# Attention, two gated convolution layers and linear attention over a 64×64 map

A Trainium2 kernel in Tile, and a series of changes to it. Each change is traced through the code, then its result is given.

The kernel keeps the activation `X` (512 channels by 4096 pixels, fp32) in SBUF through four layers. Softmax attention runs without a maximum first, and `okay` sends it to `_attention_general` when a sum leaves its bounds. Two gated layers then run depthwise convolutions as TensorE matmuls over shifted planes that pass through DRAM tiles, and a linear attention layer ends the kernel. VectorE and ScalarE empty the PSUM accumulators, and matmuls issued through `pc.matmul` are kept in program order. Tiles come from tagged pools, so each tag's slot count and the tracked accesses to every tile order the work.

## The inputs

The reference program's inputs, by name, type and shape:

~~~text
x: float32 [1, 512, 64, 64]
L0_conv_wq: float32 [512, 512]
L0_conv_wk: float32 [512, 512]
L0_conv_wv: float32 [512, 512]
L0_conv_wo: float32 [512, 512]
L1_conv_w_in: float32 [1024, 512]
L1_conv_b_in: float32 [1024]
L1_conv_dw_w: float32 [896, 1, 7, 7]
L1_conv_dw_b: float32 [896]
L1_conv_pw0_w: float32 [256, 128]
L1_conv_pw0_b: float32 [256]
L1_conv_pw1_w: float32 [512, 256]
L1_conv_pw1_b: float32 [512]
L1_conv_w_out: float32 [512, 512]
L1_conv_b_out: float32 [512]
L2_conv_w_in: float32 [1024, 512]
L2_conv_b_in: float32 [1024]
L2_conv_dw_w: float32 [896, 1, 7, 7]
L2_conv_dw_b: float32 [896]
L2_conv_pw0_w: float32 [256, 128]
L2_conv_pw0_b: float32 [256]
L2_conv_pw1_w: float32 [512, 256]
L2_conv_pw1_b: float32 [512]
L2_conv_w_out: float32 [512, 512]
L2_conv_b_out: float32 [512]
L3_conv_w_qkv: float32 [768, 512, 1, 1]
L3_conv_s_qkv: float32 [768]
L3_conv_b_qkv: float32 [768]
L3_conv_w_dw: float32 [768, 1, 5, 5]
L3_conv_s_dw: float32 [768]
L3_conv_b_dw: float32 [768]
L3_conv_w_pw: float32 [768]
L3_conv_s_pw: float32 [768]
L3_conv_b_pw: float32 [768]
L3_conv_g_norm: float32 [512]
L3_conv_bt_norm: float32 [512]
L3_conv_w_proj: float32 [512, 512, 1, 1]
L3_conv_s_proj: float32 [512]
L3_conv_b_proj: float32 [512]
~~~

## The kernel

This version passes the check below.

~~~python
import math
from contextlib import ExitStack
import concourse.bass as bass
import concourse.tile as tile
from concourse import mybir
from concourse.bass import ts
from concourse.masks import make_identity
from concourse._compat import with_exitstack
FP = mybir.dt.float32
AF = mybir.ActivationFunctionType
ALU = mybir.AluOpType
AX = mybir.AxisListType
PSUM = bass.MemoryType.PSUM
P = 128
C = 512
NC = C // P
H = W = 64
N = H * W
BLK = 512
NB = N // BLK
ROWS = BLK // W
HEADS = 8
D = C // HEADS
GROUP = 16
GN_EPS = 1e-5
KS = 7
NDW = 7
KS3 = 5
NQKV = 6
L3_EPS = 1e-5
_VECS = []
for _l in ("L1", "L2"):
    _VECS += [
        (f"{_l}_conv_b_in", 8),
        (f"{_l}_conv_dw_b", 7),
        (f"{_l}_conv_pw0_b", 2),
        (f"{_l}_conv_pw1_b", 4),
        (f"{_l}_conv_b_out", 4),
    ]
for _v in ("s_qkv", "b_qkv", "s_dw", "b_dw", "w_pw", "s_pw", "b_pw"):
    _VECS.append((f"L3_conv_{_v}", 6))
for _v in ("g_norm", "bt_norm", "s_proj", "b_proj"):
    _VECS.append((f"L3_conv_{_v}", 4))
_VEC_AT, _at = {}, 0
for _v, _n in _VECS:
    _VEC_AT[_v] = (_at, _n)
    _at += _n
NVEC = _at
class _Form:
    def __init__(self, phy, phx, jy, by, bx, oy, ox):
        self.phy, self.phx, self.jy, self.by, self.bx, self.oy, self.ox = (
            phy, phx, jy, by, bx, oy, ox,
        )
        self.planes = phy * phx
        self.ch = 32 // self.planes
        self.rows, self.w = H // phy, W // phx
        self.half = self.rows // 2
        self.fh, self.fw = self.rows + jy * by - 1, self.w + bx - 1
        self.plane = self.fh * self.fw
        self.n = self.half * self.w
        self.rounds = BLK // self.n
        self.nr = 16 // self.ch
FORM = _Form(2, 4, 2, 2, 3, (-1, -2), (-1, -1, -1, -1))
FORM3 = _Form(4, 4, 2, 1, 2, (0, 0, -1, -1), (0, 0, -1, -1))
def _group_params(nc, small, psum, stats, gmask):
    mv = small.tile([P, NC, 2], FP, tag="gn_mv", name="gn_mv")
    for c in range(NC):
        nc.vector.bn_aggr(mv[:, c, :], stats[:, c, :, :].rearrange("p b s -> p (b s)"))
    ps = psum.tile([P, BLK], FP, tag="mm", name="gn_ps")
    nc.tensor.matmul(ps[:, 0:NC], gmask, mv[:, :, 0], start=True, stop=True)
    mean = small.tile([P, NC], FP, tag="gn_mean", name="gn_mean")
    nc.vector.tensor_copy(mean, ps[:, 0:NC])
    d = small.tile([P, NC], FP, tag="gn_d", name="gn_d")
    nc.vector.tensor_sub(d, mv[:, :, 0], mean)
    nc.vector.tensor_mul(d, d, d)
    nc.vector.tensor_add(d, d, mv[:, :, 1])
    ps = psum.tile([P, BLK], FP, tag="mm", name="gn_ps")
    nc.tensor.matmul(ps[:, 0:NC], gmask, d, start=True, stop=True)
    a = small.tile([P, NC], FP, tag="gn_a", name="gn_a")
    nc.vector.tensor_scalar(a, ps[:, 0:NC], GN_EPS, None, ALU.add)
    s = small.tile([P, NC], FP, tag="gn_s", name="gn_s")
    nc.scalar.activation(s, a, AF.Sqrt)
    r = small.tile([P, NC], FP, tag="gn_r", name="gn_r")
    nc.vector.reciprocal(r, s)
    t = small.tile([P, NC], FP, tag="gn_t", name="gn_t")
    nc.vector.tensor_mul(t, r, r)
    nc.vector.tensor_mul(t, t, a)
    nc.vector.tensor_scalar(t, t, -0.5, 1.5, ALU.mult, ALU.add)
    nc.vector.tensor_mul(r, r, t)
    return mean, r
@with_exitstack
def trunk_kernel(ctx: ExitStack, tc: tile.TileContext, a: dict, out: bass.AP):
    nc = tc.nc
    base = ctx.enter_context(tc.tile_pool(name="base", bufs=1))
    small = ctx.enter_context(tc.tile_pool(name="small", bufs=1))
    X = base.tile([P, NC, N], FP, tag="X", name="X")
    for b in range(NB):
        for c in range(NC):
            eng = nc.sync if c % 2 == 0 else nc.scalar
            eng.dma_start(out=X[:, c, ts(b, BLK)], in_=a["x"][c, :, ts(b, BLK)])
    vec = base.tile([P, NVEC], FP, tag="vec", name="vec")
    nc.gpsimd.dma_start(out=vec, in_=a["vecs"])
    def vcol(name, i):
        at, n = _VEC_AT[name]
        return vec[:, at + i : at + i + 1]
    def vall(name):
        at, n = _VEC_AT[name]
        return vec[:, at : at + n]
    ident = base.tile([P, P], FP, tag="ident", name="ident")
    make_identity(nc, ident)
    gmask = base.tile([P, P], FP, tag="gmask", name="gmask")
    nc.gpsimd.memset(gmask, 1.0 / GROUP)
    for cm, step, first in ((1, -GROUP, 0), (-1, GROUP, GROUP - 1)):
        nc.gpsimd.affine_select(
            out=gmask,
            in_=gmask,
            compare_op=ALU.is_ge,
            fill=0.0,
            base=first,
            pattern=[[step, P // GROUP], [0, GROUP]],
            channel_multiplier=cm,
        )
    neg2 = base.tile([D, 1], FP, tag="neg2", name="neg2")
    nc.vector.memset(neg2, -2.0)
    def new_stats():
        return small.tile([P, NC, NB, 6], FP, tag="stats", name="stats")
    dram = ctx.enter_context(tc.tile_pool(name="dram", bufs=1, space=bass.MemoryType.DRAM))
    F = [dram.tile([P, FORM.planes, FORM.plane], FP, tag=f"F{i}", name=f"F{i}") for i in range(NDW)]
    F3 = [
        dram.tile([P, FORM3.planes, FORM3.plane], FP, tag=f"G{i}", name=f"G{i}")
        for i in range(NQKV)
    ]
    stats = _attention(tc, a, X, vcol, ident, gmask, neg2, small, new_stats)
    stats = _gated_convs(tc, a, X, vcol, gmask, small, new_stats, stats, F)
    _linear_attention(tc, a, X, vcol, vall, ident, gmask, small, stats, F3, out)
def _attention_general(tc, a, X, O, ident, neg2):
    nc = tc.nc
    scale = D ** -0.5
    gain_in = 1.0 / math.sqrt(C)
    KR = 97
    NT = N // P
    QT = BLK // P
    with tc.tile_pool(name="att1", bufs=1) as p1, tc.tile_pool(
        name="att2", bufs=2
    ) as p2, tc.tile_pool(name="pt", bufs=4) as ptp, tc.tile_pool(
        name="ps_s", bufs=4, space=PSUM
    ) as ps_s, tc.tile_pool(name="ps_av", bufs=2, space=PSUM) as ps_av, tc.tile_pool(
        name="ps_mm", bufs=2, space=PSUM
    ) as ps_mm:
        qa = p1.tile([KR, N], FP, tag="qa", name="qa")
        ka = p1.tile([KR, N], FP, tag="ka", name="ka")
        nc.gpsimd.memset(qa[64:96, :], 0.0)
        nc.gpsimd.memset(qa[64:65, :], 1.0)
        nc.gpsimd.memset(ka[64:96, :], 0.0)
        nc.gpsimd.memset(ka[96:97, :], 1.0)
        V = p1.tile([P, NT, 3 * D], FP, tag="V", name="V")
        nc.gpsimd.memset(V[:, :, D : 2 * D], 1.0)
        def project(h):
            w = p1.tile([P, NC, P], FP, tag="wqk", name=f"wqk{h}")
            nc.sync.dma_start(out=w, in_=a["L0_wqk"][h])
            for b in range(NB):
                cols = ts(b, BLK)
                ps = ps_mm.tile([P, BLK], FP, tag="mm", name="ps_qk")
                for c in range(NC):
                    nc.tensor.matmul(
                        ps, w[:, c, :], X[:, c, cols], start=(c == 0), stop=(c == NC - 1)
                    )
                nc.scalar.activation(qa[0:D, cols], ps[0:D, :], AF.Copy, scale=2 * scale * gain_in)
                nc.vector.tensor_scalar(ka[0:D, cols], ps[D:P, :], gain_in, None, ALU.mult)
                sq = p2.tile([D, BLK], FP, tag="sq", name="sq")
                nc.scalar.activation(sq, qa[0:D, cols], AF.Square)
                psa = ps_mm.tile([P, BLK], FP, tag="mm", name="ps_a")
                nc.tensor.matmul(psa[0:1, :], neg2, sq, start=True, stop=True)
                nc.vector.tensor_copy(qa[96:97, cols], psa[0:1, :])
                nc.scalar.copy(ka[64:65, cols], psa[0:1, :])
        def values(pair):
            w = p1.tile([P, NC, P], FP, tag="wv", name=f"wv{pair}")
            nc.sync.dma_start(out=w, in_=a["L0_wv"][pair])
            for g in range(NT // QT):
                ps = ps_mm.tile([P, BLK], FP, tag="mm", name="ps_v")
                for i in range(QT):
                    for c in range(NC):
                        nc.tensor.matmul(
                            ps[:, ts(i, P)],
                            X[:, c, ts(g * QT + i, P)],
                            w[:, c, :],
                            start=(c == 0),
                            stop=(c == NC - 1),
                        )
                psv = ps.rearrange("p (i d) -> p i d", i=QT)
                vs = V[:, ts(g, QT), :]
                nc.scalar.activation(vs[:, :, 0:D], psv[:, :, 0:D], AF.Copy, scale=gain_in)
                nc.vector.tensor_scalar(
                    vs[:, :, 2 * D : 3 * D], psv[:, :, D:P], gain_in, None, ALU.mult
                )
        def largest(b):
            psm = ps_mm.tile([P, BLK], FP, tag="mm", name="ps_m")
            for i in range(QT):
                t = b * QT + i
                mx = p2.tile([P, NB], FP, tag="mx", name="mx")
                for j in range(NB):
                    ps = ps_s.tile([P, BLK], FP, tag="s", name="ps_s1")
                    nc.tensor.matmul(
                        ps, qa[:, ts(t, P)], ka[:, ts(j, BLK)], start=True, stop=True
                    )
                    nc.vector.tensor_reduce(mx[:, j : j + 1], ps, AX.X, ALU.max)
                m = p2.tile([P, 1], FP, tag="m", name="m")
                nc.vector.tensor_reduce(m, mx, AX.X, ALU.max)
                nc.tensor.matmul(psm[0:1, ts(i, P)], m, ident, start=True, stop=True)
            row = qa[96:97, ts(b, BLK)]
            nc.vector.tensor_sub(row, row, psm[0:1, :])
        def attend(h, b):
            pair, odd = divmod(h, 2)
            cols = ts(b, BLK)
            av = ps_av.tile([P, BLK], FP, tag="av", name="av")
            pts = {}
            def score(t):
                ps = ps_s.tile([P, BLK], FP, tag="s", name="ps_s2")
                nc.tensor.matmul(ps, ka[:, ts(t, P)], qa[:, cols], start=True, stop=True)
                pts[t] = ptp.tile([P, BLK], FP, tag="pt", name="pt")
                nc.scalar.activation(pts[t], ps, AF.Exp)
            ahead = 2
            for t in range(NT + ahead):
                if t < NT:
                    score(t)
                if t >= ahead:
                    u = t - ahead
                    nc.tensor.matmul(
                        av,
                        V[:, u, odd * D : odd * D + P],
                        pts.pop(u),
                        start=(u == 0),
                        stop=(u == NT - 1),
                    )
            mine, ones = (slice(D, P), slice(0, D)) if odd else (slice(0, D), slice(D, P))
            rd = p2.tile([P, BLK], FP, tag="rd", name="rd")
            nc.vector.reciprocal(rd[mine, :], av[ones, :])
            nc.vector.tensor_mul(O[pair][mine, cols], av[mine, :], rd[mine, :])
        for h in range(HEADS):
            if h % 2 == 0:
                values(h // 2)
            project(h)
            largest(0)
            for b in range(NB):
                if b + 1 < NB:
                    largest(b + 1)
                attend(h, b)
def _normalize(tc, X, gmask, small, psum, new_stats):
    nc = tc.nc
    st = new_stats()
    for b in range(NB):
        for c in range(NC):
            nc.vector.bn_stats(st[:, c, b, :], X[:, c, ts(b, BLK)])
    mean, rstd = _group_params(nc, small, psum, st, gmask)
    for b in range(NB):
        for c in range(NC):
            xs = X[:, c, ts(b, BLK)]
            nc.vector.tensor_scalar(
                xs, xs, mean[:, c : c + 1], rstd[:, c : c + 1], ALU.subtract, ALU.mult
            )
SUM_LOW, SUM_HIGH = 1e-20, 1e30
def _attention_pairs(tc, a, X, QO, gmask, small, new_stats, okay):
    nc = tc.nc
    scale = D ** -0.5
    gain_in = 1.0 / math.sqrt(C)
    NT = N // P
    QT = BLK // P
    AHEAD = 2
    with tc.tile_pool(name="att1", bufs=1) as p1, tc.tile_pool(
        name="att2", bufs=2
    ) as p2, tc.tile_pool(name="att3", bufs=3) as p3, tc.tile_pool(name="pt", bufs=5) as ptp, tc.tile_pool(
        name="ps_s", bufs=3, space=PSUM
    ) as ps_s, tc.tile_pool(name="ps_av", bufs=1, space=PSUM) as ps_av:
        class _Halves:
            def tile(self, shape, dtype, tag, name):
                return ps_s.tile([P, 2 * BLK], FP, tag="s", name=name)[:, 0:BLK]
        ps_mm = _Halves()
        _normalize(tc, X, gmask, small, ps_mm, new_stats)
        halves = p1.tile([P, 2], FP, tag="halves", name="halves")
        nc.vector.memset(halves, 0.0)
        nc.vector.memset(halves[0:D, 0:1], -2.0)
        nc.vector.memset(halves[D:P, 1:2], -2.0)
        ones = p1.tile([P, D], FP, tag="ones", name="ones")
        nc.vector.memset(ones, 1.0)
        good = p1.tile([P, BLK], FP, tag="good", name="good")
        nc.vector.memset(good, 1.0)
        K = p1.tile([P, N], FP, tag="K", name="K")
        V = p1.tile([P, NT, P], FP, tag="V", name="V")
        A = p1.tile([P, NT, 2], FP, tag="A", name="A")
        def project(pair):
            w = p1.tile([P, 3, NC, P], FP, tag="wqkv", name=f"wqkv{pair}")
            nc.sync.dma_start(out=w, in_=a["L0_wqkv"][pair])
            Q = QO[pair]
            psa = ps_mm.tile([P, BLK], FP, tag="mm", name="ps_a")
            for b in range(NB):
                cols = ts(b, BLK)
                for n in range(2):
                    ps = ps_s.tile([P, 2 * BLK], FP, tag="s", name="ps_qk")[:, 0:BLK]
                    for c in range(NC):
                        nc.tensor.matmul(
                            ps, w[:, n, c, :], X[:, c, cols], start=(c == 0), stop=(c == NC - 1)
                        )
                    if n == 0:
                        nc.scalar.activation(Q[:, cols], ps, AF.Copy, scale=2 * scale * gain_in)
                    else:
                        nc.vector.tensor_scalar(K[:, cols], ps, gain_in, None, ALU.mult)
                sq = p3.tile([P, BLK], FP, tag="row", name="sq")
                nc.scalar.activation(sq, Q[:, cols], AF.Square)
                ps = ps_s.tile([P, 2 * BLK], FP, tag="s", name="ps_v")[:, 0:BLK]
                for i in range(QT):
                    for c in range(NC):
                        nc.tensor.matmul(
                            ps[:, ts(i, P)],
                            X[:, c, ts(b * QT + i, P)],
                            w[:, 2, c, :],
                            start=(c == 0),
                            stop=(c == NC - 1),
                        )
                nc.vector.tensor_scalar(
                    V[:, ts(b, QT), :].rearrange("p t d -> p (t d)"), ps, gain_in, None, ALU.mult
                )
                for i in range(QT):
                    t = b * QT + i
                    nc.tensor.matmul(
                        psa[:, 2 * t : 2 * t + 2], sq[:, ts(i, P)], halves, start=True, stop=True
                    )
            nc.vector.tensor_copy(A.rearrange("p t h -> p (t h)"), psa[:, 0 : 2 * NT])
        def scores(pair, b, t):
            cols = ts(b, BLK)
            ps = ps_s.tile([P, 2 * BLK], FP, tag="s", name="ps_s")
            pt = ptp.tile([P, 2 * BLK], FP, tag="pt", name="pt")
            for half in range(2):
                for h in range(2):
                    rows = slice(h * D, (h + 1) * D)
                    nc.tensor.matmul(
                        ps[ts(half, D), ts(h, BLK)],
                        K[rows, t * P + half * D : t * P + (half + 1) * D],
                        QO[pair][rows, cols],
                        start=True,
                        stop=True,
                    )
            for h in range(2):
                nc.scalar.activation(
                    pt[:, ts(h, BLK)], ps[:, ts(h, BLK)], AF.Exp, bias=A[:, t, h : h + 1]
                )
            return pt
        def values(av, t, pt):
            for half in range(2):
                keys = slice(half * D, (half + 1) * D)
                for h in range(2):
                    rows = slice(h * D, (h + 1) * D)
                    nc.tensor.matmul(
                        av[half][rows, :], V[keys, t, rows], pt[keys, ts(h, BLK)],
                        start=(t == 0), stop=(t == NT - 1),
                    )
        def close(pair, b, av, acc):
            ps = ps_mm.tile([P, BLK], FP, tag="mm", name="ps_d")
            for h in range(2):
                nc.tensor.matmul(
                    ps[h * D : (h + 1) * D, :], ones, acc[:, ts(h, BLK)], start=True, stop=True
                )
            rd = p3.tile([P, BLK], FP, tag="row", name="rd")
            nc.vector.reciprocal(rd, ps)
            nc.vector.tensor_mul(QO[pair][:, ts(b, BLK)], av, rd)
            nc.vector.scalar_tensor_tensor(
                good, rd, 1.0 / SUM_HIGH, good, ALU.is_ge, ALU.mult
            )
            nc.vector.scalar_tensor_tensor(good, rd, 1.0 / SUM_LOW, good, ALU.is_le, ALU.mult)
        for pair in range(HEADS // 2):
            project(pair)
            done = None
            for b in range(NB):
                av = [
                    ps_av.tile([P, BLK], FP, tag=f"av{i}", name=f"av{i}") for i in range(2)
                ]
                acc = p2.tile([P, 2 * BLK], FP, tag="acc", name="acc")
                pts = {}
                for t in range(NT + AHEAD):
                    if t < NT:
                        pts[t] = scores(pair, b, t)
                    if t == AHEAD + 1 and done is not None:
                        close(*done)
                    if t >= AHEAD:
                        u = t - AHEAD
                        pt = pts.pop(u)
                        values(av, u, pt)
                        if u == 0:
                            first = pt
                        elif u == 1:
                            nc.vector.tensor_add(acc, first, pt)
                        else:
                            nc.vector.tensor_add(acc, acc, pt)
                avs = p3.tile([P, BLK], FP, tag="row", name="avs")
                nc.scalar.copy(avs, av[0])
                nc.vector.tensor_add(avs, avs, av[1])
                done = (pair, b, avs, acc)
            close(*done)
        one = p1.tile([P, 1], FP, tag="one", name="one")
        nc.vector.tensor_reduce(one, good, AX.X, ALU.min)
        ps = ps_mm.tile([P, BLK], FP, tag="mm", name="ps_ok")
        nc.tensor.matmul(ps[0:1, 0:1], one, ones[:, 0:1], start=True, stop=True)
        nc.vector.tensor_scalar(okay, ps[0:1, 0:1], float(P), None, ALU.is_ge)
def _attention(tc, a, X, vcol, ident, gmask, neg2, small, new_stats):
    nc = tc.nc
    gain_out = 1.0 / math.sqrt(C)
    opool = tc.alloc_tile_pool(name="opool", bufs=1, side="right")
    O = [opool.tile([P, N], FP, tag=f"O{i}", name=f"O{i}") for i in range(NC)]
    okay = small.tile([1, 1], mybir.dt.int32, tag="okay", name="okay")
    _attention_pairs(tc, a, X, O, gmask, small, new_stats, okay)
    found = nc.values_load(okay[0:1, 0:1])
    with tc.If(found < 1):
        _attention_general(tc, a, X, O, ident, neg2)
    stats = new_stats()
    with tc.tile_pool(name="wo", bufs=1, side="right") as wop, tc.tile_pool(
        name="xin", bufs=2, side="right"
    ) as xinp, tc.tile_pool(name="ps_o", bufs=4, space=PSUM) as ps_o:
        wo = wop.tile([P, NC, C], FP, tag="wo", name="wo")
        nc.scalar.dma_start(out=wo, in_=a["L0_wo"])
        for b in range(NB):
            cols = ts(b, BLK)
            xin = xinp.tile([P, NC, BLK], FP, tag="xin", name="xin")
            for c in range(NC):
                nc.sync.dma_start(out=xin[:, c, :], in_=a["x"][c, :, cols])
            for o in range(NC):
                ps = ps_o.tile([P, BLK], FP, tag="o", name="ps_o")
                for c in range(NC):
                    nc.tensor.matmul(
                        ps, wo[:, c, ts(o, P)], O[c][:, cols], start=(c == 0), stop=(c == NC - 1)
                    )
                nc.vector.scalar_tensor_tensor(
                    X[:, o, cols], ps, gain_out, xin[:, o, :], ALU.mult, ALU.add
                )
                nc.vector.bn_stats(stats[:, o, b, :], X[:, o, cols])
    opool.release()
    return stats
class _PlaneConv:
    def __init__(self, ctx, tc, form, F, psum, nl, bufs):
        nc = self.nc = tc.nc
        self.tc, self.f, self.F, self.psum, self.nl = tc, form, F, psum, nl
        f = form
        sp = ctx.enter_context(tc.tile_pool(name="pcv", bufs=1))
        self.sp3 = ctx.enter_context(tc.tile_pool(name="pcs", bufs=bufs))
        self.pair = 2 if f.n < 256 else 1
        self.out = {}
        for oy in sorted(set(f.oy)):
            for ox in sorted(set(f.ox)):
                for i in range(4 // len(set(f.oy)) // len(set(f.ox))):
                    t = sp.tile(
                        [P, self.pair, f.fh, f.fw], FP, tag=f"o{oy}{ox}{i}", name="plane"
                    )
                    nc.gpsimd.memset(t, 0.0)
                    self.out.setdefault((oy, ox), []).append(t)
        self.turned = sp.tile([P, f.n // 32, f.planes, 32], FP, tag="turned", name="turned")
    def matmul(self, *args, **kw):
        self.tc.keep_in_program_order(self.nc.tensor.matmul(*args, **kw))
    def pixels(self, x, k):
        f = self.f
        py, px = divmod(k * self.pair, f.phx)
        v = x.rearrange("p (r y w x) -> p y x r w", r=f.rows, y=f.phy, x=f.phx)
        return v[:, py, px : px + self.pair, :, :]
    def take(self, i, k, fill):
        f = self.f
        py, px = divmod(k * self.pair, f.phx)
        oy, ox = f.oy[py], f.ox[px]
        ring = self.out[oy, ox]
        t = ring.pop(0)
        ring.append(t)
        inner = t[:, :, -oy : -oy + f.rows, -ox : -ox + f.w]
        fill(inner)
        self.nc.scalar.dma_start(
            out=self.F[i][:, k * self.pair : (k + 1) * self.pair, :],
            in_=t.rearrange("p n r w -> p n (r w)"),
        )
    def load(self, i, hf, wT, r):
        nc, f = self.nc, self.f
        nl = self.nl
        w = self.sp3.tile([P, nl, 4, f.by * f.bx, 32], FP, tag="T", name="T")
        nc.sync.dma_start(
            out=w.rearrange("p r g b m -> p r (g b m)"),
            in_=wT[i, r : r + nl].rearrange("r p x -> p r x"),
        )
        run = (f.half + f.by - 1) * f.fw
        S = self.sp3.tile([P, nl, 4, run], FP, tag="S", name="S")
        F = self.F[i]
        chan = f.planes * f.plane
        for j in range(4):
            rho, jy = divmod(j, f.jy)
            src = bass.AP(
                F.tensor,
                F.offset
                + (rho * f.nr + r) * 4 * f.ch * chan
                + (hf * f.half + jy * f.by) * f.fw,
                [[f.plane, 32], [f.ch * chan, 4 * nl], [1, run]],
            )
            nc.sync.dma_start(out=S[ts(j, 32)].rearrange("p r g n -> p (r g) n"), in_=src)
        return w, S
    def conv(self, i, hf, wT, finish, dst):
        nc, f = self.nc, self.f
        for r0 in range(0, f.nr, f.rounds):
            ps = [self.psum.tile([P, BLK], FP, tag="mm", name="ps_cv") for _ in range(2)]
            for r in range(r0, r0 + f.rounds):
                if r % self.nl == 0:
                    w, S = self.load(i, hf, wT, r)
                for b in range(f.by * f.bx):
                    by, bx = divmod(b, f.bx)
                    for rho in range(2):
                        rows = ts(rho, 64)
                        for g in range(4):
                            self.matmul(
                                ps[rho][ts(g, 32), ts(r - r0, f.n)].rearrange(
                                    "p (r w) -> p r w", w=f.w
                                ),
                                w[rows, r % self.nl, g, b, :],
                                S[rows, r % self.nl, g, :].rearrange(
                                    "p (r w) -> p r w", w=f.fw
                                )[:, by : by + f.half, bx : bx + f.w],
                                start=(b == 0),
                                stop=(b == f.by * f.bx - 1),
                            )
            for rho in range(2):
                c0 = (rho * f.nr + r0) * f.ch
                nc.vector.transpose(
                    self.turned[:, :, :, c0 : c0 + f.rounds * f.ch].rearrange(
                        "p b l (r c) -> p r b l c", c=f.ch
                    ),
                    ps[rho].rearrange(
                        "p (r b l c) -> p r b l c", r=f.rounds, l=f.planes, c=f.ch
                    ),
                )
            if r0 == 0:
                yield
        nb = f.n // 32
        for q in range(4):
            if f.phy == 4:
                out = dst[q].rearrange("p (r w x) -> p x r w", w=f.w, x=f.phx)
                turned = self.turned[:, :, ts(q, f.phx), :]
            else:
                out = dst[q].rearrange("p (r y w x) -> p y x r w", y=f.phy, w=f.w, x=f.phx)
                turned = self.turned[:, ts(q, nb // 4), :, :]
            nc.vector.transpose(out, turned.rearrange("p b l c -> p l b c"))
            finish(dst[q])
        yield
@with_exitstack
def _gated_convs(ctx, tc, a, X, vcol, gmask, small, new_stats, stats, F):
    nc = tc.nc
    wp = ctx.enter_context(tc.tile_pool(name="cw", bufs=1))
    w2p = ctx.enter_context(tc.tile_pool(name="cw2", bufs=6))
    tmp = ctx.enter_context(tc.tile_pool(name="ctmp", bufs=8))
    hp = ctx.enter_context(tc.tile_pool(name="ch", bufs=24))
    ps_mm = ctx.enter_context(tc.tile_pool(name="ps_mm", bufs=4, space=PSUM))
    ps_cv = ctx.enter_context(tc.tile_pool(name="ps_cv", bufs=4, space=PSUM))
    pc = _PlaneConv(ctx, tc, FORM, F, ps_cv, 1, 4)
    for layer in ("L1", "L2"):
        pre = f"{layer}_conv_"
        pw0 = wp.tile([P, 256], FP, tag="pw0", name=f"pw0_{layer}")
        nc.sync.dma_start(out=pw0, in_=a[f"{layer}_pw0"])
        pw1 = wp.tile([P, 2, 512], FP, tag="pw1", name=f"pw1_{layer}")
        nc.sync.dma_start(out=pw1, in_=a[f"{layer}_pw1"])
        def weights(name, i):
            t = w2p.tile([P, NC, P], FP, tag="w", name=f"{name}_{layer}")
            nc.sync.dma_start(out=t, in_=a[f"{layer}_{name}"][i])
            return t
        w_gate = wp.tile([P, NC, P], FP, tag="w_gate", name=f"w_gate_{layer}")
        nc.sync.dma_start(out=w_gate, in_=a[f"{layer}_w_in"][0])
        w_in = [weights("w_in", 1 + i) for i in range(4)]
        mean, rstd = _group_params(nc, small, ps_mm, stats, gmask)
        stats = new_stats()
        def normal(view, shape):
            xn = []
            for c in range(NC):
                t = tmp.tile([P, BLK], FP, tag="tmp", name="xn")
                nc.vector.tensor_scalar(
                    shape(t), view(X[:, c, :]), mean[:, c : c + 1], rstd[:, c : c + 1],
                    ALU.subtract, ALU.mult,
                )
                xn.append(t)
            return xn
        def product(w, hs):
            ps = ps_mm.tile([P, BLK], FP, tag="mm", name="ps")
            for c, h in enumerate(hs):
                pc.matmul(ps, w(c), h, start=(c == 0), stop=(c == len(hs) - 1))
            return ps
        def fused(chunks, k):
            xn = normal(
                lambda x: pc.pixels(x, k)[:, 0],
                lambda t: t.rearrange("p (r w) -> p r w", w=FORM.w),
            )
            for i in chunks:
                ps = product(lambda c: w_in[i][:, c, :], xn)
                pc.take(
                    i, k,
                    lambda dst: nc.scalar.activation(
                        dst[:, 0], ps.rearrange("p (r w) -> p r w", w=FORM.w), AF.Identity,
                        bias=vcol(pre + "b_in", 1 + i),
                    ),
                )
                if k == 7 and len(w_in) < NDW:
                    w_in.append(weights("w_in", 1 + len(w_in)))
        H0, H1, H2 = {}, {}, {}
        def finish(i, hf, d, qs):
            for q in qs:
                if i == 0:
                    xn = normal(lambda x: x[:, ts(4 * hf + q, BLK)], lambda t: t)
                    ps = product(lambda c: w_gate[:, c, :], xn)
                    bias = vcol(pre + "b_in", 0)
                    H0[q] = d[q]
                elif i < 3:
                    o = i - 1
                    ps = product(lambda c: pw0[:, ts(o, P)], [H0[q]])
                    bias = vcol(pre + "pw0_b", o)
                    H1[o, q] = d[q]
                else:
                    o = i - 3
                    ps = product(lambda c: pw1[:, c, ts(o, P)], [H1[0, q], H1[1, q]])
                    bias = vcol(pre + "pw1_b", o)
                    H2[o, q] = d[q]
                nc.vector.scalar_tensor_tensor(d[q], ps, bias, d[q], ALU.add, ALU.mult)
        def project(b, h2):
            for o in range(NC):
                ps = product(lambda c: w_out[o][:, c, :], h2)
                xs = X[:, o, ts(b, BLK)]
                nc.vector.scalar_tensor_tensor(
                    xs, ps, vcol(pre + "b_out", o), xs, ALU.add, ALU.add
                )
                nc.vector.bn_stats(stats[:, o, b, :], xs)
        made = [(chunks, k) for chunks in ((0, 1), (2, 3), (4, 5), (6,)) for k in range(8)]
        def fill(n):
            for _ in range(n):
                if made:
                    fused(*made.pop(0))
        fill(10)
        then = {0: (2, 2), 1: (2, 2), 2: (2, 2), 3: (3, 3), 4: (2, 2)}
        units = [(i, hf) for hf in range(2) for i in range(NDW)]
        last = None
        w_out = []
        waiting = []
        for k, (i, hf) in enumerate(units):
            d = [hp.tile([P, BLK], FP, tag="h", name=f"h{i}") for _ in range(4)]
            def bias(t):
                nc.scalar.activation(t, t, AF.Identity, bias=vcol(pre + "dw_b", i))
            for part, _ in enumerate(pc.conv(i, hf, a[f"{layer}_T"], bias, d)):
                if last:
                    finish(*last, (2 * part, 2 * part + 1))
                fill(then.get(k, (0, 0))[part])
                if part == 0 and waiting and k > NDW:
                    project(*waiting.pop(0))
            if last and last[0] == NDW - 1:
                waiting = [(4 * last[1] + q, [H2[o, q] for o in range(NC)]) for q in range(4)]
            if k == 5:
                w_out = [weights("w_out", o) for o in range(NC)]
            last = (i, hf, d)
        assert not made
        finish(*last, range(4))
        for q in range(4):
            project(4 + q, [H2[o, q] for o in range(NC)])
    return stats
@with_exitstack
def _linear_attention(ctx, tc, a, X, vcol, vall, ident, gmask, small, stats, F, out):
    nc = tc.nc
    pre = "L3_conv_"
    f = FORM3
    QT = BLK // P
    vcs = 1.0 / N
    lq = ctx.enter_context(tc.tile_pool(name="lq", bufs=1))
    w_proj = lq.tile([P, NC, C], FP, tag="w_proj", name="w_proj")
    nc.scalar.dma_start(out=w_proj, in_=a["L3_w_proj"])
    ksum = small.tile([P, NC, NB], FP, tag="ksum", name="ksum")
    def blocks(x):
        return x.rearrange("p (h r y w) -> p h y r w", h=2, r=f.half, y=f.phy)
    def plane_row(pool, i, hf, py):
        t = pool.tile([P, f.phx, f.half, f.fw], FP, tag="row", name="row")
        at = (hf * f.half - f.oy[py]) * f.fw
        nc.sync.dma_start(
            out=t.rearrange("p x r w -> p x (r w)"),
            in_=F[i][:, py * f.phx : (py + 1) * f.phx, at : at + f.half * f.fw],
        )
        return t
    def positive(dst, t, add):
        d = dst.rearrange("p (r w x) -> p x r w", r=f.half, x=f.phx)
        for x in range(f.phx):
            if x and f.ox[x] == f.ox[x - 1]:
                continue
            n = sum(o == f.ox[x] for o in f.ox)
            nc.vector.tensor_scalar(
                d[:, x : x + n], t[:, x : x + n, :, -f.ox[x] : -f.ox[x] + f.w],
                0.0, add, ALU.max, ALU.add,
            )
    with ExitStack() as st:
        wp = st.enter_context(tc.tile_pool(name="lw", bufs=1))
        w2p = st.enter_context(tc.tile_pool(name="lw2", bufs=4))
        tmp = st.enter_context(tc.tile_pool(name="ltmp", bufs=7))
        rowp = st.enter_context(tc.tile_pool(name="lrow", bufs=2))
        kvp = st.enter_context(tc.tile_pool(name="kv", bufs=33))
        ps_vk = st.enter_context(tc.tile_pool(name="ps_vk", bufs=1, space=PSUM))
        ps_mm = st.enter_context(tc.tile_pool(name="ps_mm", bufs=4, space=PSUM))
        pc = _PlaneConv(st, tc, f, F, ps_mm, 2, 3)
        def weights(i):
            t = w2p.tile([P, NC, P], FP, tag="w", name="w_qkv")
            nc.sync.dma_start(out=t, in_=a["L3_w_qkv"][i])
            return t
        w_qkv = [weights(i) for i in range(4)]
        alpha = wp.tile([P, NQKV], FP, tag="alpha", name="alpha")
        beta = wp.tile([P, NQKV], FP, tag="beta", name="beta")
        nc.vector.tensor_mul(beta, vall(pre + "w_pw"), vall(pre + "s_pw"))
        nc.vector.tensor_mul(alpha, beta, vall(pre + "s_dw"))
        nc.vector.tensor_mul(beta, beta, vall(pre + "b_dw"))
        nc.vector.tensor_add(beta, beta, vall(pre + "b_pw"))
        eps = wp.tile([P, 1], FP, tag="eps", name="eps")
        nc.vector.memset(eps, L3_EPS)
        mean, rstd = _group_params(nc, small, ps_mm, stats, gmask)
        def product(w, hs):
            ps = ps_mm.tile([P, BLK], FP, tag="mm", name="ps")
            for c, h in enumerate(hs):
                pc.matmul(ps, w(c), h, start=(c == 0), stop=(c == len(hs) - 1))
            return ps
        def fused(p, k):
            xn = []
            for c in range(NC):
                t = tmp.tile([P, BLK], FP, tag="tmp", name="xn")
                nc.vector.tensor_scalar(
                    t.rearrange("p (n r w) -> p n r w", n=2, w=f.w),
                    pc.pixels(X[:, c, :], k),
                    mean[:, c : c + 1],
                    rstd[:, c : c + 1],
                    ALU.subtract,
                    ALU.mult,
                )
                xn.append(t)
            for i in (2 * p, 2 * p + 1):
                ps = product(lambda c: w_qkv[i][:, c, :], xn)
                pc.take(
                    i, k,
                    lambda dst: nc.scalar.activation(
                        dst, ps.rearrange("p (n r w) -> p n r w", n=2, w=f.w), AF.Identity,
                        bias=vcol(pre + "b_qkv", i), scale=vcol(pre + "s_qkv", i),
                    ),
                )
                if k == 7 and len(w_qkv) < NQKV:
                    w_qkv.append(weights(len(w_qkv)))
        made = [(p, k) for p in range(3) for k in range(8)]
        def fill(n):
            for _ in range(n):
                fused(*made.pop(0))
        def conv(i, hf):
            agg[i, hf] = [kvp.tile([P, BLK], FP, tag="kv", name=f"agg{i}") for _ in range(4)]
            def affine(t):
                nc.scalar.activation(
                    t, t, AF.Relu if i < 2 else AF.Identity,
                    bias=beta[:, i : i + 1], scale=alpha[:, i : i + 1],
                )
            return pc.conv(i, hf, a["L3_T"], affine, agg[i, hf])
        def convs(units, between):
            between = list(between)
            for u in units:
                for _ in conv(*u):
                    if between:
                        between.pop(0)()
            for f in between:
                f()
        agg = {}
        vkp = [ps_vk.tile([P, C], FP, tag=f"vk{c}", name=f"vkp{c}") for c in range(NC)]
        pbias = small.tile([P, NC], FP, tag="pbias", name="pbias")
        def gather(hf, q):
            b = 4 * hf + q
            ks = []
            for i in range(2):
                t = kvp.tile([P, BLK], FP, tag="kv", name="k")
                positive(t, plane_row(rowp, NC + i, hf, q), 0.0)
                ks.append(t)
            ks += [agg[i, hf][q] for i in range(2)]
            v = [agg[2 + i, hf][q] for i in range(NC)]
            for c in range(NC):
                nc.vector.tensor_reduce(ksum[:, c, b : b + 1], ks[c], AX.X, ALU.add)
            def turn(src, t, name):
                ps = ps_mm.tile([P, BLK], FP, tag="mm", name="ps_t")
                for c in range(NC):
                    tc.keep_in_program_order(
                        nc.tensor.transpose(ps[:, ts(c, P)], src[c][:, ts(t, P)], ident)
                    )
                sb = tmp.tile([P, BLK], FP, tag="tmp", name=name)
                if name == "kT":
                    nc.scalar.activation(sb, ps, AF.Identity, bias=eps[:, 0:1])
                else:
                    nc.vector.tensor_copy(sb, ps)
                return sb
            def part(o):
                ps = product(lambda c: w_proj[:, c, ts(o, P)], v)
                t = tmp.tile([P, BLK], FP, tag="tmp", name="pv")
                nc.scalar.activation(
                    t, ps, AF.Identity, bias=pbias[:, o : o + 1], scale=vcol(pre + "s_proj", o)
                )
                xs = blocks(X[:, o, :])[:, hf, q]
                nc.gpsimd.tensor_tensor(
                    xs, xs, t.rearrange("p (r w) -> p r w", r=f.half), ALU.add
                )
            def step(t):
                kT, vT = turn(ks, t, "kT"), turn(v, t, "vT")
                part(t)
                for c in range(NC):
                    pc.matmul(
                        vkp[c],
                        vT[:, ts(c, P)],
                        kT,
                        start=(b == 0 and t == 0),
                        stop=(b == NB - 1 and t == QT - 1),
                    )
            return [lambda t=t: step(t) for t in range(QT)]
        fill(10)
        convs([(0, 0), (1, 0)], [lambda: fill(2)] * 4)
        convs([(2, 0), (3, 0)], [lambda: fill(2)] * 3)
        ps = ps_mm.tile([P, BLK], FP, tag="mm", name="ps_pb")
        for o in range(NC):
            for c in range(NC):
                pc.matmul(
                    ps[:, o : o + 1],
                    w_proj[:, c, ts(o, P)],
                    vcol(pre + "bt_norm", c),
                    start=(c == 0),
                    stop=(c == NC - 1),
                )
        nc.vector.tensor_mul(pbias, ps[:, 0:NC], vall(pre + "s_proj"))
        nc.vector.tensor_add(pbias, pbias, vall(pre + "b_proj"))
        convs([(4, 0), (5, 0)], [])
        for q, units in enumerate(((0,), (1, 2), (3,), (4, 5))):
            convs([(i, 1) for i in units], gather(0, q))
        for q in range(4):
            convs([], gather(1, q))
        vk = []
        for c in range(NC):
            t = kvp.tile([P, BLK], FP, tag="kv", name="vk")
            nc.scalar.activation(t, vkp[c], AF.Copy, scale=vcs)
            vk.append(t)
            nc.vector.tensor_scalar(
                w_proj[:, c, :], w_proj[:, c, :], vcol(pre + "g_norm", c), None, ALU.mult
            )
        ps = []
        for d in range(NC):
            ps.append(ps_mm.tile([P, BLK], FP, tag="mm", name="ps_M"))
            for c in range(NC):
                pc.matmul(
                    ps[d], vk[c][:, ts(d, P)], w_proj[:, c, :], start=(c == 0), stop=(c == NC - 1)
                )
        M = w_proj
        for d in range(NC):
            nc.scalar.copy(M[:, d, :], ps[d])
    with tc.tile_pool(name="le", bufs=1) as ep, tc.tile_pool(name="lqb", bufs=3) as qp, tc.tile_pool(
        name="lo", bufs=3
    ) as op, tc.tile_pool(name="lrow", bufs=4) as rowp, tc.tile_pool(name="ps_e", bufs=4, space=PSUM) as ps_e, tc.tile_pool(
        name="ps_z", bufs=2, space=PSUM
    ) as ps_z:
        km = ep.tile([P, NC], FP, tag="km", name="km")
        nc.vector.tensor_reduce(km, ksum, AX.X, ALU.add)
        nc.vector.tensor_scalar(km, km, 1.0 / N, L3_EPS, ALU.mult, ALU.add)
        kmb = ep.tile([P, NC, P], FP, tag="kmb", name="kmb")
        nc.vector.tensor_copy(kmb, km.unsqueeze(2).to_broadcast([P, NC, P]))
        for b in range(NB):
            hf, py = divmod(b, f.phy)
            q = qp.tile([P, NC, BLK], FP, tag="q", name="q")
            for d in range(NC):
                positive(q[:, d, :], plane_row(rowp, d, hf, py), L3_EPS)
            psz = ps_z.tile([P, BLK], FP, tag="z", name="ps_z")
            for d in range(NC):
                nc.tensor.matmul(
                    psz, kmb[:, d, :], q[:, d, :], start=(d == 0), stop=(d == NC - 1)
                )
            rz = op.tile([P, BLK], FP, tag="rz", name="rz")
            nc.vector.tensor_scalar(rz, psz, L3_EPS, None, ALU.add)
            nc.vector.reciprocal(rz, rz)
            for o in range(NC):
                ps = ps_e.tile([P, BLK], FP, tag="e", name="ps_y")
                for d in range(NC):
                    nc.tensor.matmul(
                        ps, M[:, d, ts(o, P)], q[:, d, :], start=(d == 0), stop=(d == NC - 1)
                    )
                y = op.tile([P, BLK], FP, tag="y", name="y")
                nc.vector.tensor_mul(y, ps, rz)
                y3 = y.rearrange("p (r w) -> p r w", r=f.half)
                nc.vector.scalar_tensor_tensor(
                    y3, y3, vcol(pre + "s_proj", o), blocks(X[:, o, :])[:, hf, py],
                    ALU.mult, ALU.add,
                )
                nc.sync.dma_start(out=out[o, :, ts(b, BLK)], in_=y)
def kernel(**inputs):
    import numpy as np
    import concourse.bacc as bacc
    from concourse.bass_utils import run_bass_kernel_spmd
    g = {k: np.asarray(v) for k, v in inputs.items()}
    def chunks(m):
        return m.reshape(m.shape[0] // P, P, *m.shape[1:]).swapaxes(0, 1)
    def cols(v):
        return v.reshape(-1, P).T
    def taps(w, form):
        n, k, _ = w.shape
        f = form
        rows = w.reshape(n // P, 2, f.nr, 4, f.ch, k, k)
        T = np.zeros(
            (n // P, f.nr, 2, f.jy, f.ch, f.planes, 4, f.by, f.bx, f.planes, f.ch), w.dtype
        )
        for jy, pin, by, bx, pout in np.ndindex(f.jy, f.planes, f.by, f.bx, f.planes):
            (py, px), (yo, xo) = divmod(pin, f.phx), divmod(pout, f.phx)
            y = f.phy * (f.by * jy + by + f.oy[py]) + py - yo + k // 2
            x = f.phx * (bx + f.ox[px]) + px - xo + k // 2
            if 0 <= y < k and 0 <= x < k:
                for ch in range(f.ch):
                    T[:, :, :, jy, ch, pin, :, by, bx, pout, ch] = rows[
                        :, :, :, :, ch, y, x
                    ].swapaxes(1, 2)
        return T.reshape(n // P, f.nr, P, -1)
    def order(form):
        f = form
        p = np.arange(P).reshape(2 * f.nr, 4, f.ch)
        return p.transpose(1, 0, 2).reshape(P)
    def permuted(v, orders):
        return np.concatenate([v[P * i : P * (i + 1)][o] for i, o in enumerate(orders)])
    given = [np.arange(P)] + NDW * [np.argsort(order(FORM))]
    o3, same = order(FORM3), np.arange(P)
    given3 = [same, same, o3, o3, same, same]
    taken3 = [o[o3] for o in given3[2:]]
    agg3 = [o[o3] for o in given3]
    orders = {v: agg3 for v in ("s_dw", "b_dw", "w_pw", "s_pw", "b_pw")}
    orders |= {"b_in": given, "s_qkv": given3, "b_qkv": given3, "g_norm": taken3, "bt_norm": taken3}
    def vec(name):
        o = orders.get(name.split("_conv_")[1])
        return permuted(g[name], o) if o else g[name]
    wq, wk, wv = (g[f"L0_conv_w{n}"] for n in "qkv")
    arrays = {
        "x": g["x"].reshape(NC, P, N),
        "vecs": np.concatenate([cols(vec(name)) for name, _ in _VECS], axis=1),
        "L0_wqk": np.stack(
            [
                chunks(np.concatenate([wq[ts_], wk[ts_]], axis=0).T)
                for ts_ in (slice(h * D, (h + 1) * D) for h in range(HEADS))
            ]
        ),
        "L0_wqkv": np.stack(
            [
                np.stack([chunks(w[p * P : (p + 1) * P].T) for w in (wq, wk, wv)], axis=1)
                for p in range(HEADS // 2)
            ]
        ),
        "L0_wv": np.stack([chunks(wv[p * P : (p + 1) * P].T) for p in range(HEADS // 2)]),
        "L0_wo": chunks(g["L0_conv_wo"].T),
        "L3_T": taps(permuted(g["L3_conv_w_dw"][:, 0], given3), FORM3),
        "L3_w_proj": chunks(permuted(g["L3_conv_w_proj"].reshape(C, C).T, taken3)),
    }
    w_qkv = chunks(permuted(g["L3_conv_w_qkv"].reshape(768, C), given3).T)
    arrays["L3_w_qkv"] = np.stack([w_qkv[:, :, P * i : P * (i + 1)] for i in range(NQKV)])
    for l in ("L1", "L2"):
        w_in = chunks(permuted(g[f"{l}_conv_w_in"], given).T)
        arrays[f"{l}_w_in"] = np.stack([w_in[:, :, P * i : P * (i + 1)] for i in range(8)])
        arrays[f"{l}_T"] = taps(permuted(g[f"{l}_conv_dw_w"][:, 0], given[1:]), FORM)
        arrays[f"{l}_pw0"] = g[f"{l}_conv_pw0_w"].T
        arrays[f"{l}_pw1"] = chunks(g[f"{l}_conv_pw1_w"].T)
        w_out = chunks(g[f"{l}_conv_w_out"].T)
        arrays[f"{l}_w_out"] = np.stack([w_out[:, :, P * i : P * (i + 1)] for i in range(NC)])
    arrays = {f"in_{k}_dram": np.ascontiguousarray(v) for k, v in arrays.items()}
    nc = bacc.Bacc("TRN2", target_bir_lowering=False, num_devices=1)
    aps = {
        k[3:-5]: nc.dram_tensor(k, v.shape, mybir.dt.from_np(v.dtype), kind="ExternalInput").ap()
        for k, v in arrays.items()
    }
    out = nc.dram_tensor("out_0_dram", (NC, P, N), FP, kind="ExternalOutput").ap()
    with tile.TileContext(nc) as tc:
        trunk_kernel(tc, aps, out)
    r = run_bass_kernel_spmd(nc, [arrays], core_ids=[0])
    y = r.results[0]["out_0_dram"].reshape(C, 2, 4, H // 8, W)
    return y.transpose(0, 1, 3, 2, 4).reshape(1, C, H, W)
~~~

## The check

Each version is built for the chip and then run in the instruction-level simulator with its race detector on. The run must end, and the outputs must be finite and agree with the reference within bounds. A version can fail by a data race (a PSUM bank conflict among them), a semaphore race, a deadlock, NaN or inf, wrong values, a read of memory that it has not written, or a refusal by the build. The simulator fills memory that was never written with NaN and refuses most reads of bytes that still belong to an earlier tile. Tile gives a tile its slot at its first write; tiles of one tag take their slots in the order in which the code first writes them, while other ready work may be reordered; a deadlock over slots is found when the kernel is built.

## Change 1, to the kernel above

~~~diff
--- before.py
+++ after.py
@@ -434,9 +434,9 @@
     opool.release()
     return stats
 class _PlaneConv:
-    def __init__(self, ctx, tc, form, F, psum, nl, bufs):
+    def __init__(self, ctx, tc, form, F, tmp, psum, nl, bufs):
         nc = self.nc = tc.nc
-        self.tc, self.f, self.F, self.psum, self.nl = tc, form, F, psum, nl
+        self.tc, self.f, self.F, self.tmp, self.psum, self.nl = tc, form, F, tmp, psum, nl
         f = form
         sp = ctx.enter_context(tc.tile_pool(name="pcv", bufs=1))
         self.sp3 = ctx.enter_context(tc.tile_pool(name="pcs", bufs=bufs))
@@ -497,7 +497,7 @@
     def conv(self, i, hf, wT, finish, dst):
         nc, f = self.nc, self.f
         for r0 in range(0, f.nr, f.rounds):
-            ps = [self.psum.tile([P, BLK], FP, tag="mm", name="ps_cv") for _ in range(2)]
+            ps = [self.psum.tile([P, BLK], FP, tag="cv", name="ps_cv") for _ in range(2)]
             for r in range(r0, r0 + f.rounds):
                 if r % self.nl == 0:
                     w, S = self.load(i, hf, wT, r)
@@ -545,11 +545,11 @@
     nc = tc.nc
     wp = ctx.enter_context(tc.tile_pool(name="cw", bufs=1))
     w2p = ctx.enter_context(tc.tile_pool(name="cw2", bufs=6))
-    tmp = ctx.enter_context(tc.tile_pool(name="ctmp", bufs=8))
+    tmp = ctx.enter_context(tc.tile_pool(name="ctmp", bufs=6))
     hp = ctx.enter_context(tc.tile_pool(name="ch", bufs=24))
     ps_mm = ctx.enter_context(tc.tile_pool(name="ps_mm", bufs=4, space=PSUM))
     ps_cv = ctx.enter_context(tc.tile_pool(name="ps_cv", bufs=4, space=PSUM))
-    pc = _PlaneConv(ctx, tc, FORM, F, ps_cv, 1, 4)
+    pc = _PlaneConv(ctx, tc, FORM, F, tmp, ps_cv, 1, 4)
     for layer in ("L1", "L2"):
         pre = f"{layer}_conv_"
         pw0 = wp.tile([P, 256], FP, tag="pw0", name=f"pw0_{layer}")
@@ -692,8 +692,9 @@
         rowp = st.enter_context(tc.tile_pool(name="lrow", bufs=2))
         kvp = st.enter_context(tc.tile_pool(name="kv", bufs=33))
         ps_vk = st.enter_context(tc.tile_pool(name="ps_vk", bufs=1, space=PSUM))
-        ps_mm = st.enter_context(tc.tile_pool(name="ps_mm", bufs=4, space=PSUM))
-        pc = _PlaneConv(st, tc, f, F, ps_mm, 2, 3)
+        ps_mm = st.enter_context(tc.tile_pool(name="ps_mm", bufs=2, space=PSUM))
+        ps_cv = st.enter_context(tc.tile_pool(name="ps_cv", bufs=2, space=PSUM))
+        pc = _PlaneConv(st, tc, f, F, tmp, ps_cv, 2, 3)
         def weights(i):
             t = w2p.tile([P, NC, P], FP, tag="w", name="w_qkv")
             nc.sync.dma_start(out=t, in_=a["L3_w_qkv"][i])
@@ -835,7 +836,8 @@
             )
         ps = []
         for d in range(NC):
-            ps.append(ps_mm.tile([P, BLK], FP, tag="mm", name="ps_M"))
+            pool, tag = (ps_mm, "mm") if d < 2 else (ps_cv, "cv")
+            ps.append(pool.tile([P, BLK], FP, tag=tag, name="ps_M"))
             for c in range(NC):
                 pc.matmul(
                     ps[d], vk[c][:, ts(d, P)], w_proj[:, c, :], start=(c == 0), stop=(c == NC - 1)
~~~

The change gives the convolution accumulators of `_linear_attention` their own two-slot PSUM pool, leaves `ps_mm` two slots, spreads the four `ps_M` tiles over both pools, hands `tmp` to `_PlaneConv`, and shrinks `ctmp` to six slots. Two things are to be checked: whether all four `ps_M` tiles can be held until `w_proj` is overwritten, and whether six `ctmp` slots suffice for the `xn` tiles of `normal`.

`ps_vk` has four one-slot tags, and `ps_mm` and `ps_cv` have `bufs=2`. Each tile is 512 fp32 per partition, one 2 KiB bank (the Trainium skill, "PSUM — Partial Sum Buffer"), so 4 + 2 + 2 fills the eight. `M = w_proj`, and `nc.scalar.copy(M[:, d, :], ps[d])` overwrites a chunk that all four `ps_M` products read, so four accumulators must stand together. Two carry `mm` and two `cv`. Earlier `mm` tiles are emptied by copies, activations, `tensor_scalar` or `tensor_mul`, and earlier `cv` tiles by the transposes into `turned`. None of those touches `M` or waits for anything later in the code, since at most 32 of the 33 `kv` slots are held at once, so four slots come free and all sixteen matmuls can run without waiting for a copy.

`normal` writes four `xn` tiles. `fused` gives them to at most two `product` calls and `finish` to one, before `normal` runs again. Four of six slots serve one call, and two serve the next. For a slot, its third tile waits only for matmuls earlier in the code, whose `ps` tiles rotate through four `mm` slots. `_PlaneConv` stores `tmp`, and both calls pass it in the new position.

Verdict: it passes the check.

Result: the version passed the check.

## Change 2, on top of change 1

~~~diff
--- before.py
+++ after.py
@@ -545,7 +545,7 @@
     nc = tc.nc
     wp = ctx.enter_context(tc.tile_pool(name="cw", bufs=1))
     w2p = ctx.enter_context(tc.tile_pool(name="cw2", bufs=6))
-    tmp = ctx.enter_context(tc.tile_pool(name="ctmp", bufs=6))
+    tmp = ctx.enter_context(tc.tile_pool(name="ctmp", bufs=8))
     hp = ctx.enter_context(tc.tile_pool(name="ch", bufs=24))
     ps_mm = ctx.enter_context(tc.tile_pool(name="ps_mm", bufs=4, space=PSUM))
     ps_cv = ctx.enter_context(tc.tile_pool(name="ps_cv", bufs=4, space=PSUM))
~~~

The change raises the slot count of the `ctmp` pool in `_gated_convs` from six to eight. Two things are to be checked: whether the SBUF pools open together during `_gated_convs` fit in a partition with the two added slots, and whether each `xn` tile from `normal` keeps its slot until the last `product` that reads it has finished.

Per partition `X` takes 65,536 bytes, and the rest of `base` and `small` 2,688 with each tile rounded up to 32 bytes. `cw` takes 7,168, `cw2` 6 × 2,048 = 12,288, `ctmp` now 8 × 2,048 = 16,384 and `ch` 24 × 2,048 = 49,152. `FORM` gives four planes of 35 × 18 fp32, which with `turned` make `pcv` 18,304. `pcs` is 4 × (3,072 + 4,896) = 31,872. The sum is 203,392 bytes. The Trainium skill, "SBUF — State Buffer", puts the usable part at about 208 KiB, 212,992 bytes. `opool.release()` and the closed attention pools come earlier, so the eight slots fit.

A call of `normal` writes four `xn` tiles on VectorE, and the matmuls of one or two `product` calls read them. A slot returns only after all accesses to its tile. Eight slots hold two calls' tiles, and a third call's first write waits for the first call's matmuls. These stand earlier in the code, and their `ps` tiles are emptied by the activation in `fused` or by `scalar_tensor_tensor` in `finish`, so every slot returns.

Verdict: it passes the check.

Result: the version passed the check.

## Change 3, on top of change 1

~~~diff
--- before.py
+++ after.py
@@ -836,8 +836,7 @@
             )
         ps = []
         for d in range(NC):
-            pool, tag = (ps_mm, "mm") if d < 2 else (ps_cv, "cv")
-            ps.append(pool.tile([P, BLK], FP, tag=tag, name="ps_M"))
+            ps.append(ps_mm.tile([P, BLK], FP, tag="mm", name="ps_M"))
             for c in range(NC):
                 pc.matmul(
                     ps[d], vk[c][:, ts(d, P)], w_proj[:, c, :], start=(c == 0), stop=(c == NC - 1)
~~~

The change allocates all four `ps_M` tiles from `ps_mm` under the tag `mm`, where two of them came from `ps_cv`. Two things are to be checked: whether every earlier `mm` tile of `ps_mm` is released before the first `ps_M` matmul needs a slot, and whether the third `ps_M` tile can get a slot before the copies into `M` overwrite the `w_proj` its matmuls read.

The last users of `mm` before the loop are the `turn` and `part` tiles of `gather(1, 3)` in `step(3)`. Each is emptied by one activation or `nc.vector.tensor_copy`, and none of these waits for anything in the loop. Both `mm` slots of `ps_mm` therefore come free, and the tiles `ps[0]` and `ps[1]` take them. The first place holds.

The tag has `bufs=2`, and the loop asks for four tiles. The only readers of `ps[0]` and `ps[1]` are the copies `nc.scalar.copy(M[:, d, :], ps[d])` after the loop, so both slots stay held until those copies run. `M = w_proj`: copy 0 overwrites `w_proj[:, 0, :]` and copy 1 overwrites `w_proj[:, 1, :]`. The matmuls of `ps[2]` and `ps[3]` with c = 0 and c = 1 read these chunks earlier in the code, so both copies wait for them.

The first matmul of `ps[2]` waits for a slot, the slot for copy 0 or 1, and each copy for matmuls of `ps[2]`. Eight of sixteen matmuls run, and the circle is closed.

Verdict: it deadlocks.

Result: the version deadlocked.

~~~text
DeadlockException: Deadlock detected!
Tile ps_M_47645 (needed by I-47646, InstMatmult from kernel.py::455) is waiting for a slot of tag 'mm' of pool 'ps_mm' (bufs=2); all of that tag's slots are held by ps_M_47635, ps_M_47640.
If the tiles on a line above must be live at the same time, raise bufs= for their tag or give some of them another tag.
  line 964, in kernel: with tile.TileContext(nc) as tc:
~~~

## Change 4, on top of change 1

~~~diff
--- before.py
+++ after.py
@@ -497,7 +497,7 @@
     def conv(self, i, hf, wT, finish, dst):
         nc, f = self.nc, self.f
         for r0 in range(0, f.nr, f.rounds):
-            ps = [self.psum.tile([P, BLK], FP, tag="cv", name="ps_cv") for _ in range(2)]
+            ps = [self.psum.tile([P, BLK], FP, tag="mm", name="ps_cv") for _ in range(2)]
             for r in range(r0, r0 + f.rounds):
                 if r % self.nl == 0:
                     w, S = self.load(i, hf, wT, r)
~~~

The change renames the tag of the `ps_cv` accumulators in `conv` from `cv` to `mm`, while two `ps_M` tiles in `_linear_attention` still use the tag `cv`. Two things are to be checked: whether the two accumulators of each `conv` round get slots separate from those of `product`, and whether all tags of `ps_vk`, `ps_mm` and `ps_cv` together fit in the eight PSUM banks.

In `conv` the accumulators come from `self.psum`, which is `ps_cv` in both callers, while `product` draws from `ps_mm`. A tag shares slots only within its own pool, so the name `mm` in `ps_cv` does not touch the `mm` slots of `ps_mm`. Each round writes two `ps_cv` tiles, and its tag has at least two slots. The first place holds.

A pool reserves `bufs` slots for every tag used in it. In `_gated_convs`, `ps_cv` has the single tag `mm` with four slots, and 4 + 4 banks fit. In `_linear_attention` the pool serves two names: `mm` from `conv`, and `cv` from `(ps_mm, "mm") if d < 2 else (ps_cv, "cv")`. With `bufs=2` that is four tiles of 2 KiB, four banks.

`ps_vk` keeps `vk0` to `vk3` at one bank each, and `ps_mm` keeps two. PSUM has eight banks (the Trainium skill, "PSUM — Partial Sum Buffer"), so 8 - 4 - 2 = 2 remain for a pool that needs four. The three pools are open together, so `ps_cv` cannot be placed.

Verdict: the build refuses it.

Result: the version was refused by the build.

~~~text
ValueError: Not enough space for pool "ps_cv" with 8 kb per partition, max_allocated=0 in MemoryType.PSUM. There was 2 banks left
  Pool allocated at kernel.py:696
  line 966, in kernel: trunk_kernel(tc, aps, out)
~~~

## Change 5, on top of change 1

~~~diff
--- before.py
+++ after.py
@@ -822,8 +822,11 @@
         nc.vector.tensor_mul(pbias, ps[:, 0:NC], vall(pre + "s_proj"))
         nc.vector.tensor_add(pbias, pbias, vall(pre + "b_proj"))
         convs([(4, 0), (5, 0)], [])
-        for q, units in enumerate(((0,), (1, 2), (3,), (4, 5))):
-            convs([(i, 1) for i in units], gather(0, q))
+        for q in range(4):
+            if q < 3:
+                convs([(2 * q, 1), (2 * q + 1, 1)], gather(0, q))
+            else:
+                convs([], gather(0, q))
         for q in range(4):
             convs([], gather(1, q))
         vk = []
~~~

The change runs the second-half convolutions in pairs beside the first three `gather(0, q)` calls and leaves the fourth without convolutions. Two things are to be checked: whether every `agg[i, 1]` tile is written before `gather(1, q)` reads it, and whether each `kv` tile a `conv` writes can get one of 33 slots without waiting on a `step` that itself waits for that write through `turned` or `ps_cv`.

The pairs for `q` = 0, 1, 2 are units 0 and 1, 2 and 3, 4 and 5 of half 1. All six `conv` generators run to their end before the loop over `gather(1, q)`, so each `agg[i, 1]` tile is written ahead of its reads. The first place holds.

Every `step` reads all six `agg` and two `k` tiles of its `gather`, so eight slots return only after `step(3)`. For `q` = 0 and 1 the shortage falls in the pair's second `conv`, and `step(3)` follows with no convolution between.

Before the third pair, 12 tiles of half 0, 16 of half 1 and two `k` tiles hold 30 slots. `conv(4, 1)` fills three more, 33, and its fourth transpose waits for `step(3)`. That transpose has yet to read `self.turned`, so the first-round transposes of `conv(5, 1)` cannot write it, and their accumulators keep both `cv` slots. The second round's matmuls wait for those slots. The PE work of `step(3)` stands behind these matmuls, since `keep_in_program_order` covers both. The circle is closed.

Verdict: it deadlocks.

Result: the version deadlocked.

~~~text
DeadlockException: Deadlock detected!
Tile agg4_46580 (needed by I-46777, InstStreamTranspose from kernel.py::540) is waiting for a slot of tag 'kv' of pool 'kv' (bufs=33); all of that tag's slots are held by agg0_44242, agg0_44243, agg0_45637, agg0_45638, agg0_45639, agg0_45640, agg1_44506, agg1_44507, agg1_45865, agg1_45866, agg1_45867, agg1_45868, agg2_44770, agg2_44771, agg2_46107, agg2_46108, agg2_46109, agg2_46110, agg3_45034, agg3_45035, agg3_46335, agg3_46336, agg3_46337, agg3_46338, agg4_45273, agg4_45274, agg4_46577, agg4_46578, agg4_46579, agg5_45449, agg5_45450, k_46563, k_46568.
Tile ps_cv_46917 (needed by I-46926, InstMatmult from kernel.py::455) is waiting for a slot of tag 'cv' of pool 'ps_cv' (bufs=2); all of that tag's slots are held by ps_cv_46809, ps_cv_46810.
[cut]
~~~
